# A change to a kernel

A Trainium2 kernel in raw Bass for eight cores. Each change is traced through the code before it is run; then its result is given, and at the end why.

## The inputs

From the reference program:

~~~python
kernel_name = 'mk_vit_tower_d1_tok_img4096_r4_a9e5e8'
~~~

The reference program's inputs, by name, type and shape, before any split over the cores:

~~~text
x: float32 [32, 64, 64, 2]
L0_tok_A_abslog: float32 [64, 64]
L0_tok_A_phase: float32 [64, 64]
L0_attn_Wq: float32 [1024, 4096]
L0_attn_Wk: float32 [1024, 1024]
L0_attn_Wv: float32 [1024, 1024]
L0_attn_Wo: float32 [4096, 1024]
L0_ffn_gate_w: float32 [8, 1024]
L0_ffn_base_w: float32 [1024, 1024]
L0_ffn_base_b: float32 [1024]
L0_ffn_lora_A: float32 [8, 16, 1024]
L0_ffn_lora_B: float32 [8, 1024, 16]
~~~

## The kernel

This version passes the check below. Parts that the changes do not touch are left out, as marked.

~~~python
from contextlib import ExitStack
import numpy as np
import concourse.bass as bass
from concourse import mybir
F32 = mybir.dt.float32
F16 = mybir.dt.float16
BF16 = mybir.dt.bfloat16
ALU = mybir.AluOpType
ACT = mybir.ActivationFunctionType
X = mybir.AxisListType.X
CORES = 8
P = 128
BATCH, POS, NST = 32, 64, 64
SEQS = BATCH // CORES
HID = 1024
HALF = HID // 2
TOK = SEQS * POS
TILES = TOK // P
KC = HID // P
HEADS, KVH, DH = 32, 8, 128
GRP = HEADS // KVH
H2 = GRP // 2
QW, KVW = GRP * DH, 2 * DH
GW = QW + KVW
STEPS = KVH * TILES
NE, RANK = 8, 16
ER = NE * RANK
AGW = ER + NE
PARTS = (F16, BF16)
SCORE = 1.0 / float(np.sqrt(DH))
LORA_SCALE = 2.0
EPS = 1e-5
BIG = 1e30
COARSE = 16
FINE = HID // COARSE
HH = P // NST
HJ = POS // HH
CHUNK = 8
CHUNKS = HJ // CHUNK
# ... lines 40 to 42 left out
PAIRS = KC // 2
AUX = ["ag"] + [("base", c) for c in range(KC)] + ["lb"]
AUX_PER_GROUP = 2
PIECES = []
for g in range(KVH):
    PIECES += [("w", g, i) for i in range(PAIRS)] + (AUX[(g - 2) * AUX_PER_GROUP:(g - 1) * AUX_PER_GROUP] if g > 1 else [])
SPLIT_BY = {a: k + 1 for k, a in enumerate(PIECES)}
POOLED = [a[0] != "w" or (a[1] > 1 and a[2] == PAIRS - 1) for a in PIECES]
STAGE = 6
SLOT = 2 * GW
WO_N = HEADS // 2
WO_RING = 6
WO_LAG = 4
WO_EARLY = 3
def wo_slot(m):
    return m % WO_EARLY if m < 3 * WO_EARLY else m % (2 * WO_EARLY)
def wo_before(m):
# ... lines 60 to 66 stand in the diff
def constants():
    p = np.arange(P)
    pos = p % POS
    inv = (1.0 / (np.float32(10000.0) ** (2.0 * np.arange(DH // 2, dtype=np.float32) / np.float32(DH)))).astype(np.float32)
    fr = pos[:, None].astype(np.float32) * inv[None, :]
    causal = pos[:, None] >= np.arange(POS)[None, :]
    s, t = p[:, None], p[None, :]
    mid = POS // 2 - 1
    cum = ((s % POS <= t % POS) * 1.0 - (s % POS <= mid) * 1.0) * (s // POS == t // POS) / 16.0
    mult = [FINE * a for a in range(COARSE)] + [1] + list(range(FINE))
    return {
        "ident": np.eye(P, dtype=np.float32),
        "rope": (np.sqrt(SCORE) * np.concatenate([np.cos(fr), np.sin(fr), -np.sin(fr)], axis=1)).astype(np.float32),
        "masks": np.concatenate([np.where(causal, 0.0, -BIG), (pos[:, None] <= np.arange(POS)[None, :]) * 1.0], axis=1).astype(np.float32),
        "cum": cum.astype(np.float32),
        "mult": np.broadcast_to(np.array(mult, np.float32), (P, len(mult))).copy(),
        "before": np.broadcast_to((np.arange(NE)[None, :] < np.arange(NE)[:, None]).astype(np.float32).reshape(1, NE * NE), (P, NE * NE)).copy(),
# ... lines 84 to 86 left out
class Region:
    def __init__(self, tensor, words):
        self.tensor, self.words, self.used = tensor, words, 0
    def take(self, *shape, dt=F32):
        n = int(np.prod(shape))
        w = n if dt == F32 else n // 2
        assert self.used + w <= self.words, (self.used, w, self.words)
        flat = self.tensor[:, self.used:self.used + w]
        self.used += w
        if dt != F32:
            flat = flat.bitcast(dt)
        names = "abcde"[:len(shape)]
        return flat.rearrange(f"p ({' '.join(names)}) -> p {' '.join(names)}", **dict(zip(names, shape)))
def positive(eng, sem, value):
    if value > 0:
        eng.wait_ge(sem, value)
def tokens_stage(nc, io, m):
    sem = m.sem
    params_in, mult_in, c_in = sem("params_in"), sem("mult_in"), sem("c_in")
    mult_kept, angles, rounds, coarse_turns, fine_turns = (sem("t_" + n) for n in
        ("mult_kept", "angles", "rounds", "coarse_turns", "fine_turns"))
    dec_arg, dec_done, mags, coarse_trig, fine_trig = (sem("t_" + n) for n in
# ... lines 109 to 115 stand in the diff
    params, cs = A.take(2, HJ), A.take(2, HJ, SEQS)
    mult = A.take(MC + FINE)
    u, small = A.take(HJ), A.take(11, HJ)
    t1, c1, d1, s1 = (A.take(HJ, MC) for _ in range(4))
    pre = A.take(HJ, COARSE)
    c2, d2, s2 = (A.take(HJ, FINE) for _ in range(3))
    prod, cf = A.take(2, HJ, SEQS), A.take(2, HJ, SEQS)
    B = Region(m.base, m.base_words)
    gre, gim = (B.take(HJ, SEQS, COARSE) for _ in range(2))
    q1, q4 = (B.take(CHUNK, SEQS, COARSE) for _ in range(2))
    q3, t2 = B.take(CHUNK, SEQS, COARSE), B.take(HJ, FINE)
    own = lambda hh: slice(hh * NST, (hh + 1) * NST)
    pH = lambda q, hh: m.bank[2 * (q % 2) + hh][own(hh)].rearrange("p (j c a) -> p j c a", j=CHUNK, c=SEQS)
# ... lines 129 to 136 left out
    fine_of = lambda x: x[:, MC:MC + FINE].unsqueeze(1).broadcast_to([P, CHUNK, FINE])
    coarse_of = lambda x: x[:, 0:MC].unsqueeze(1).broadcast_to([P, HJ, MC])
    la, ph = params[:, 0, :], params[:, 1, :]
    by_fine = lambda x, q: x[:, chunk(q)].unsqueeze(2).broadcast_to([P, CHUNK, FINE])
    by_coarse = lambda x: x.unsqueeze(2).broadcast_to([P, HJ, MC])
    outer = lambda ri, q: cf[:, ri, chunk(q)].unsqueeze(3).broadcast_to([P, CHUNK, SEQS, COARSE])
    inner = lambda tab, q: tab[:, chunk(q)].unsqueeze(2).broadcast_to([P, CHUNK, SEQS, COARSE])
    def multipliers(act):
        act.dma_start(mult, io["mult"]).then_inc(mult_in, 16)
    def sync(sp):
        sp.dma_start(params.rearrange("p a j -> p (a j)"), io["params"]).then_inc(params_in, 16)
        sp.dma_start(cs.rearrange("p r j c -> p (r j c)"), io["x"]).then_inc(c_in, 16)
    def decays(pool):
# ... lines 150 to 152 left out
        for q in range(CHUNKS):
            nc.gpsimd.tensor_tensor(d2[:, chunk(q), :], by_fine(la, q), fine_of(mult), ALU.mult).then_inc(dec_arg, 1)
    def factors(pool, q):
        pool.wait_ge(coeffs, 2)
        pool.wait_ge(pre_kept, 1)
        positive(pool, g_im, q)
# ... lines 159 to 166 left out
    def tensor(pe):
        for q in range(CHUNKS):
# ... lines 169 to 172 left out
            for hh in range(HH):
                positive(pe, m.h_copied[hh], q - 1)
            for jj in range(CHUNK):
                j = q * CHUNK + jj
                for i, (w, e) in enumerate(((gre, c2), (gim, s2))):
                    for hh in range(HH):
                        last = nc.tensor.matmul(pH(q, hh)[:, jj].rearrange("p c a -> p (c a)"), e[own(hh), j, :],
                                                w[own(hh), j].rearrange("p c a -> p (c a)"), start=(i == 0), stop=(i == 1),
                                                skip_group_check=True)
            last.then_inc(h_done, 1)
    a = nc.scalar.activation
    def keep_multipliers(act):
        act.wait_ge(mult_in, 16)
        a(multP, mult, ACT.Copy).then_inc(mult_kept, 1)
# ... lines 187 to 192 left out
    def round_fine(act, q):
        act.wait_ge(angles, q + 2)
        a(fineP[q], t2[:, chunk(q), :], ACT.Identity, bias=m.magic[:]).then_inc(rounds, 1)
# ... lines 196 to 202 left out
    def trig_coarse(act):
# ... lines 204 to 207 left out
        a(c1, c1, ACT.Sin, bias=m.halfpi[:], scale=-2 * PI).then_inc(coarse_trig, 1)
    def trig_fine(act, q):
        act.wait_ge(fine_turns, q + 1)
        a(c2[:, chunk(q), :], t2[:, chunk(q), :], ACT.Abs).then_inc(mags, 1)
# ... lines 212 to 215 left out
        a(cosP(q), c2[:, chunk(q), :], ACT.Sin, bias=m.halfpi[:], scale=-2 * PI).then_inc(fine_trig, 1)
    def keep_powers(act):
        act.wait_ge(powers_done, 1)
        a(pre, preP, ACT.Copy).then_inc(pre_kept, 1)
    def copied(q, hh):
        return m.hT[own(hh)].rearrange("p a (c j) -> p j c a", c=SEQS)[:, chunk(q)], pH(q, hh)
    def copy(act, q, hh):
        act.wait_ge(h_done, q + 1)
        dst, src = copied(q, hh)
        a(dst, src, ACT.Copy).then_inc(m.h_copied[hh], 1)
    def copy_dve(dve, q, hh):
        dve.wait_ge(h_done, q + 1)
        if q:
            dve.wait_ge(m.h_copied[hh], q)
        dst, src = copied(q, hh)
        nc.vector.tensor_copy(dst, src).then_inc(m.h_copied[hh], 1)
    def vector(dve):
# ... lines 233 to 241 left out
        def angle(q):
            v.tensor_tensor(t2[:, chunk(q), :], by_fine(u, q), fine_of(multP), ALU.mult).then_inc(angles, 1)
        def turn(q):
# ... lines 245 to 247 left out
            v.scalar_tensor_tensor(t, flat(fineP[q]), MAGIC, t, ALU.subtract, ALU.subtract).then_inc(fine_turns, 1)
# ... lines 249 to 255 left out
        def factor(q):
# ... lines 257 to 262 left out
            v.tensor_tensor(gre[:, chunk(q)], q1, q2P(q), ALU.subtract).then_inc(g_re, 1)
# ... lines 264 to 298 left out
        dve.wait_ge(fine_turns, CHUNKS)
# ... lines 300 to 323 left out
    return dict(multipliers=multipliers, sync=sync, decays=decays, factors=factors, tensor=tensor, keep_multipliers=keep_multipliers,
                round_coarse=round_coarse, round_fine=round_fine, decay_coarse=decay_coarse, decay_fine=decay_fine,
                trig_coarse=trig_coarse, trig_fine=trig_fine, keep_powers=keep_powers, copy=copy, copy_dve=copy_dve, vector=vector)
def norm_stage(nc, io, m):
    sem = m.sem
    rows_done, stats, var_ready, sd_ready, rs_ready, shift_ready, x_t, x_hi, x_lo = (sem("n_" + n) for n in
        ("rows_done", "stats", "var_ready", "sd_ready", "rs_ready", "shift_ready", "x_t", "x_hi", "x_lo"))
    xn_ready = [sem(f"n_xn_ready{t}") for t in range(TILES)]
    kept_rows = [sem(f"kept{t}") for t in range(TILES)]
    m.x_split = x_lo
    TURNS = COARSE // 4
    B = Region(m.base, m.base_words)
# ... lines 336 to 343 left out
    def rows(pe):
        for hh in range(HH):
            pe.wait_ge(m.h_copied[hh], CHUNKS)
# ... lines 347 to 354 left out
    def keep(act, t, i):
        act.wait_ge(rows_done, i + 1)
        dst, src = kept(t, i)
        nc.scalar.activation(dst, src, ACT.Copy).then_inc(kept_rows[t], 1)
# ... lines 359 to 369 left out
    def root(act):
        act.wait_ge(var_ready, 1)
        nc.scalar.activation(sd[:], mv[:, :, 1:2], ACT.Sqrt, bias=m.eps[:]).then_inc(sd_ready, 1)
    def normalise(dve):
# ... lines 374 to 379 left out
        for j in range(2):
            v.tensor_scalar(xn[:, 0, half(j)], m.ht[:, 0, half(j)], mv[:, 0, 0:1], rs[:, 0, :], ALU.subtract, ALU.mult).then_inc(xn_ready[0], 1)
    def normalise_act(act):
        act.wait_ge(shift_ready, 1)
        for j in range(2):
            nc.scalar.activation(xn[:, 1, half(j)], m.ht[:, 1, half(j)], ACT.Identity, bias=shift[:], scale=rs[:, 1, :]).then_inc(xn_ready[1], 1)
# ... lines 386 to 396 left out
    def high(act, j):
        for t in range(TILES):
            act.wait_ge(x_t, TILES * j + t + 1)
            nc.scalar.activation(columns(m.xh, t, j), features(t, j), ACT.Copy).then_inc(x_hi, 1)
    def low(dve, j):
        for t in range(TILES):
            dve.wait_ge(x_hi, TILES * j + t + 1)
            nc.vector.tensor_tensor(columns(m.xl, t, j), features(t, j), columns(m.xh, t, j), ALU.subtract).then_inc(x_lo, 1)
    return dict(rows=rows, keep=keep, moments=moments, variances=variances, root=root,
                normalise=normalise, normalise_act=normalise_act, transposes=transposes,
                high=high, low=low)
def weights_stage(nc, io, m):
# ... lines 409 to 414 stand in the diff
        if piece[0] == "w":
            _, g, i = piece
            dst = [m.Wg[g % 2][x][:, 2 * i:2 * i + 2, :].rearrange("p k n -> p (k n)") for x in range(2)]
            src = io["wqkv"][g, :, 2 * i * GW:(2 * i + 2) * GW]
        elif piece[0] == "base":
            c = piece[1]
            dst, src = [m.BT[x][:, c, :] for x in range(2)], io["base"][c]
        elif piece == "ag":
            dst, src = [m.AG[x].rearrange("p k n -> p (k n)") for x in range(2)], io["ag"]
        else:
            dst, src = m.LB, io["lb"]
        return ring[:, k % STAGE, 0:src.shape[-1]], dst, src
    def split(eng, count):
        positive(eng, w_pool, sum(POOLED[:max(count, 0)]))
        positive(eng, w_vec, count - sum(POOLED[:max(count, 0)]))
    def load(eng, k):
        staged, _, src = parts(k)
        split(eng, k - STAGE + 1)
# ... lines 433 to 452 stand in the diff
    wo_high, wo_low = sem("wo_high"), sem("wo_low")
    m.wo_used = sem("wo_used")
    N = 2 * HID
    D = Region(m.work, m.work_words)
    m.late = D.take(WO_EARLY, N)
    m.late_words = D.used
    early = Region(m.stage, STAGE * SLOT).take(WO_EARLY, N)
# ... lines 460 to 462 left out
    m.WoS = [[halves[i // per].take(N, dt=dt) for dt in PARTS] for i in range(WO_RING)]
    def low_done(eng, x):
        eng.wait_ge(wo_low, x + 1)
    def load(eng, x):
        slot, before = wo_slot(x), wo_before(x)
        if before is not None:
            low_done(eng, before)
        elif slot < WO_EARLY:
            m.weights_split(eng, len(PIECES))
        else:
            eng.wait_ge(m.o_copied, STEPS)
        turn = sum(wo_slot(y) == slot for y in range(x))
        eng.dma_start(slots[slot].rearrange("p (i n) -> p i n", i=2), io["wo"][x]).then_inc(wo_in[slot], 16)
    def high(act, x):
        slot = wo_slot(x)
        act.wait_ge(wo_in[slot], 16 * sum(wo_slot(y) == slot for y in range(x + 1)))
        if x < WO_RING:
            act.wait_ge(m.q_done, STEPS - TILES if x < per else STEPS)
        else:
            act.wait_ge(m.wo_used, x - WO_RING + 1)
        nc.scalar.activation(m.WoS[x % WO_RING][0], slots[slot], ACT.Copy).then_inc(wo_high, 1)
    def low(dve, x):
        slot, part = wo_slot(x), m.WoS[x % WO_RING]
        dve.wait_ge(wo_high, x + 1)
        nc.vector.tensor_tensor(part[1], slots[slot], part[0], ALU.subtract).then_inc(wo_low, 1)
    return dict(load=load, high=high, low=low, low_done=low_done)
def attention_stage(nc, io, m):
# ... lines 490 to 509 stand in the diff
    G, KRP, KDP = KG[:, 0:TILES, :], KG[:, TILES, :], KG[:, TILES + 1, :]
    SC = bank[6][:, 0:4 * POS].rearrange("p (j t) -> p j t", j=4)
    LT = bank[6][:, 4 * POS:].rearrange("p (h t) -> p h t", h=GRP)
    OP = [bank[i][:, 0:GRP * POS].rearrange("p (h t) -> p h t", h=GRP) for i in (7, 4)]
    own = lambda b: slice(b * POS, (b + 1) * POS)
    kv_done, kv_copied, q_done = sem("kv_done"), sem("kv_copied"), sem("q_done")
    qmax_ready, q_read, qexp_done, q_roped, qrs_ready, q_decayed = (sem(n) for n in
        ("qmax_ready", "q_read", "qexp_done", "q_roped", "qrs_ready", "q_decayed"))
    kmax_ready, kexp_done, k_terms, k_roped, krs_ready, k_decayed = (sem(n) for n in
        ("kmax_ready", "kexp_done", "k_terms", "k_roped", "krs_ready", "k_decayed"))
    kabs_done, knegexp_done, kln_done, gate_ready, G_done, eG_done = (sem(n) for n in
        ("kabs_done", "knegexp_done", "kln_done", "gate_ready", "G_done", "eG_done"))
    t_done, kt_done, qt_copied, kt_high, kt_copied, qt_low = (sem(n) for n in
        ("t_done", "kt_done", "qt_copied", "kt_high", "kt_copied", "qt_low"))
# ... lines 524 to 530 stand in the diff
    def run(even, odd, fns, beside):
        for n in range(STEPS + 3):
            for name, lag in (odd if n % 2 else even):
                if lag is None:
                    if n // TILES < KVH:
                        fns[name](n // TILES)
                elif 0 <= n - lag < STEPS:
                    fns[name](n - lag, (n - lag) % 2)
                beside(n, name)
    def constants_low(pool):
        pool.wait_ge(m.ident_in, 16)
# ... lines 542 to 547 stand in the diff
            tok = slice(t * P, (t + 1) * P)
            for c in chunks:
                wv = [m.Wg[g % 2][i][:, c, cols] for i in range(2)]
                mm(out, xh[:, c, tok], wv[0], start=(c == 0), stop=False, skip_group_check=True)
                mm(out, xh[:, c, tok], wv[1], start=False, stop=False, skip_group_check=True)
                last = mm(out, xl[:, c, tok], wv[0], start=False, stop=(c == KC - 1), skip_group_check=True)
# ... lines 554 to 559 stand in the diff
                    pe.wait_ge(m.x_split, TILES * (i // 2 + 1))
                last = project(KVP[:, t, :], g, t, slice(QW, GW), range(2 * i, 2 * i + 2))
            if PAIRS - 1 in pieces:
                last.then_inc(kv_done, 1)
        def kv_second(g):
            if g == 0:
# ... lines 566 to 573 left out
        def transposes(n, p):
            g, t = n // TILES, n % TILES
            pe.wait_ge(q_roped, n + 1)
            pe.wait_ge(q_decayed, n + 1)
            pe.wait_ge(k_roped, g + 1)
            pe.wait_ge(k_decayed, g + 1)
            positive(pe, qt_copied, 2 * n)
            positive(pe, kt_copied, n)
            positive(pe, qt_low, n)
            positive(pe, o_copied, n - 1)
            nc.tensor.transpose(KRP, KR[:, g % 2, t, :], ident[:])
            nc.tensor.transpose(KDP, KD[:, g % 2, t, :], ident[:]).then_inc(kt_done, 1)
            for h in range(GRP):
                nc.tensor.transpose(TQ[:, h, :], QR[:, p, h, :], ident[:])
            for h in range(GRP):
# ... lines 589 to 592 left out
        def q_first(n, p):
            if n >= 2:
                pe.wait_ge(q_read, n - 1)
                pe.wait_ge(qexp_done, n - 1)
            q(n, p, range(KC // 2))
        def q_fifth(n, p):
            q(n, p, [KC // 2])
        def q_sixth(n, p):
            q(n, p, [KC // 2 + 1])
# ... lines 602 to 612 stand in the diff
            positive(pe, pt_copied, n)
            mm(SC, m.identb[:], m.maskb[:].unsqueeze(1).broadcast_to([P, 4, POS]), start=True, stop=False, skip_group_check=True)
            pe.wait_ge(qt_copied, 2 * (n + 1))
            pe.wait_ge(qt_low, n + 1)
            pe.wait_ge(kt_copied, n + 1)
            for hp in range(H2):
                for b in range(2):
                    rows = lambda x: QT[:, x, b, 2 * hp:2 * hp + 2, :].rearrange("p h t -> p (h t)")
                    for i, (x, y) in enumerate(((0, 0), (0, 1), (1, 0))):
                        mm(SC[:, 2 * hp + b, :], rows(x), KRT[:, y, own(b)], start=False, stop=(i == 2), skip_group_check=True)
            for b in range(2):
                last = mm(LT[own(b)].rearrange("p h t -> p (h t)"), KDT[:, own(b)], ET[:, b].rearrange("p h t -> p (h t)"),
                          start=True, stop=True, skip_group_check=True)
            last.then_inc(sc_done, 1)
        def p_transpose(n, p):
            pe.wait_ge(p_ready, n + 1)
            for hp in range(H2):
                last = mm(LT[:, 2 * hp:2 * hp + 2, :].rearrange("p h t -> p (h t)"), PR[:, p, 2 * hp:2 * hp + 2, :].rearrange("p b t -> p (b t)"),
# ... lines 631 to 644 stand in the diff
        a = nc.scalar.activation
        def q_exp(n, p):
            act.wait_ge(q_done, n + 1)
            act.wait_ge(qmax_ready, n + 1)
            positive(act, q_decayed, n - 1)
            for h in range(GRP):
                last = a(E[:, p, h, :], QP[p][:, h * DH:(h + 1) * DH], ACT.Exp, bias=qnb[:, p, h:h + 1],
                         accum_out=qsum[:, p, h:h + 1])
            last.then_inc(qexp_done, 1)
        def s_exp(n, p):
            act.wait_ge(smax_ready, n + 1)
            positive(act, p_ready, n - 1)
            for j in range(4):
                last = a(Es[:, p, j, :], SC[:, j, :], ACT.Exp, bias=snb[:, p, j:j + 1], accum_out=ssum[:, p, j:j + 1])
            last.then_inc(sexp_done, 1)
        def kv_copy(g):
            act.wait_ge(kv_done, TILES * (g + 1))
# ... lines 662 to 669 stand in the diff
            a(kx, K[:, g % 2], ACT.Abs).then_inc(kabs_done, 1)
            act.wait_ge(kabs_done, g + 1)
            a(kx, kx, ACT.Exp, scale=-1.0).then_inc(knegexp_done, 1)
            act.wait_ge(knegexp_done, g + 1)
            a(kx, kx, ACT.Ln, bias=1.0).then_inc(kln_done, 1)
        def k_exp(g):
            act.wait_ge(kmax_ready, g + 1)
            positive(act, k_decayed, g)
            for t in range(TILES):
                last = a(Ek[:, t, :], K[:, g % 2, t, :], ACT.Exp, bias=knb[:, t:t + 1], accum_out=ksum[:, t:t + 1])
            last.then_inc(kexp_done, 1)
        def t_copy(n, p):
            act.wait_ge(kt_done, n + 1)
            positive(act, sc_done, n)
            a(KRT[:, 0, :], KRP, ACT.Copy)
            a(KDT, KDP, ACT.Copy).then_inc(kt_high, 1)
            act.wait_ge(t_done, n + 1)
            for src, dst in ((TQ, QT[:, 0]), (TE, ET)):
                a(dst.rearrange("p b h t -> p h b t"), src[:].rearrange("p h (b t) -> p h b t", b=2), ACT.Copy).then_inc(qt_copied, 1)
        def decays(g):
            act.wait_ge(G_done, g + 1)
            positive(act, q_decayed, TILES * (g - 1))
            positive(act, k_decayed, g)
# ... lines 693 to 707 stand in the diff
            for _ in range(len(dims) - len(table.shape)):
                table = table.unsqueeze(1)
            return table.broadcast_to(dims)
        cos, sines = rope[:, 0, :], rope[:, 1:3, :]
        def q_max(n, p):
            dve.wait_ge(q_done, n + 1)
            positive(dve, qexp_done, n - 1)
            v.tensor_reduce(qnb[:, p, :], QP[p][:].rearrange("p (h d) -> p h d", h=GRP), X, ALU.max, negate=True).then_inc(qmax_ready, 1)
        def q_rope(n, p):
            q4 = QP[p][:].rearrange("p (h x d) -> p h x d", h=GRP, x=2)
# ... lines 718 to 723 stand in the diff
            positive(dve, t_done, n - 1)
            v.tensor_tensor(QR[:, p].rearrange("p h d -> p (h d)"), t1[:].rearrange("p h x d -> p (h x d)"),
                            t2[:].rearrange("p h x d -> p (h x d)"), ALU.add).then_inc(q_roped, 1)
        def q_decay(n, p):
            g, t = n // TILES, n % TILES
            dve.wait_ge(qexp_done, n + 1)
# ... lines 730 to 732 left out
            positive(dve, t_done, n - 1)
            for h in range(GRP):
                last = v.scalar_tensor_tensor(QD[:, p, h, :], E[:, p, h, :], qrs[:, p, h:h + 1], eG[:, g % 2, t, :], ALU.mult, ALU.mult)
            last.then_inc(q_decayed, 1)
        def s_max(n, p):
            dve.wait_ge(sc_done, n + 1)
            positive(dve, sexp_done, n - 1)
            v.tensor_reduce(snb[:, p, :], SC, X, ALU.max, negate=True).then_inc(smax_ready, 1)
        def s_prob(n, p):
# ... lines 742 to 744 left out
            positive(dve, pt_done, n - 1)
            v.tensor_tensor(PR[:, p], Es[:, p], srs[:, p, :].unsqueeze(2).broadcast_to([P, 4, POS]), ALU.mult).then_inc(p_ready, 1)
        def k_rope(g):
            Kg = K[:, g % 2]
            k4 = Kg.rearrange("p t (x d) -> p t x d", x=2)
            dims = [P, TILES, 2, DH // 2]
            dve.wait_ge(kv_copied, g + 1)
# ... lines 752 to 766 stand in the diff
            dve.wait_ge(qt_copied, 2 * n + 1)
            v.tensor_tensor(QT[:, 1].rearrange("p b h t -> p h b t"), TQ[:].rearrange("p h (b t) -> p h b t", b=2),
                            QT[:, 0].rearrange("p b h t -> p h b t"), ALU.subtract).then_inc(qt_low, 1)
        def k_decay(g):
            dve.wait_ge(kexp_done, g + 1)
            dve.wait_ge(eG_done, g + 1)
            v.reciprocal(krs, ksum).then_inc(krs_ready, 1)
            dve.wait_ge(krs_ready, g + 1)
            positive(dve, t_done, TILES * (g - 1))
            for t in range(TILES):
                last = v.scalar_tensor_tensor(KD[:, g % 2, t, :], Ek[:, t, :], krs[:, t:t + 1], eGn[:, t, :], ALU.mult, ALU.mult)
# ... lines 778 to 790 stand in the diff
    D = Region(m.work, m.work_words)
    D.used = m.late_words
    xn, lw = D.take(TILES, HID), D.take(TILES, NE, RANK)
    x2h, x2l = D.take(TILES, KC, P, dt=F16), D.take(TILES, KC, P, dt=F16)
    lwh, lwl = D.take(TILES, P, dt=F16), D.take(TILES, P, dt=F16)
    st, mv, sd, rs = D.take(TILES, 2, 6), D.take(TILES, 2), D.take(TILES, 1), D.take(TILES, 1)
    carry = D.take(1)
    lg, ew, sel, rank, wf = (D.take(TILES, NE) for _ in range(5))
    gt, eq = D.take(TILES, NE, NE), D.take(TILES, NE, NE)
    top, ntop, wsum, wr = (D.take(TILES, 1) for _ in range(4))
# ... lines 801 to 804 left out
    y_done = [sem(f"y_done{t}") for t in range(TILES)]
    h2_ready, stats, var_ready, sd_ready, rs_ready, xn_ready, hb_ready = (sem("o_" + n) for n in
        ("h2_ready", "stats", "var_ready", "sd_ready", "rs_ready", "xn_ready", "hb_ready"))
    x_t, x_hi, x_lo, lg_done, top_ready, ew_ready, lw_ready, lw_t, lw_hi, lw_lo, f_done, fin_ready, out_done = (sem("o_" + n) for n in
        ("x_t", "x_hi", "x_lo", "lg_done", "top_ready", "ew_ready", "lw_ready", "lw_t", "lw_hi", "lw_lo", "f_done", "fin_ready", "out_done"))
    link, link2 = sem("o_link"), sem("o_link2")
    cols = lambda y: slice(y * HALF, (y + 1) * HALF)
    def project(pe, t, x, ys=(0, 1)):
        for y in ys:
            if x == 0:
# ... lines 815 to 817 left out
                else:
                    pe.wait_ge(m.qt_copied, 2 * STEPS)
                    pe.wait_ge(m.qt_low, STEPS)
                    pe.wait_ge(m.kv_copied, KVH)
            pe.wait_ge(m.o_copied, ((2 * x + 1) // GRP + 1) * TILES)
            wo["low_done"](pe, x)
            for i in range(2):
                head = 2 * x + i
                for part in range(2):
                    w = m.WoS[x % WO_RING][part][:, i * HID + y * HALF:i * HID + (y + 1) * HALF]
# ... lines 828 to 833 left out
    def x_transpose(pe, t):
        pe.wait_ge(xn_ready, t + 1)
        if t == 0:
            pe.wait_ge(m.pt_copied, STEPS)
            pe.wait_ge(m.kt_copied, STEPS)
        positive(pe, x_lo, t)
        for c in range(KC):
            last = nc.tensor.transpose(XT[c // 4][:, c % 4, :], xn[:, t, c * P:(c + 1) * P], m.ident[:])
        last.then_inc(x_t, 1)
    def gates(pe, t):
        pe.wait_ge(x_lo, t + 1)
        pe.wait_ge(h2_ready, t + 1)
        positive(pe, lw_ready, t)
        m.weights_split(pe, SPLIT_BY["ag"])
        for c in range(KC):
# ... lines 849 to 852 left out
    def base(pe, t, y):
        mm = nc.tensor.matmul
# ... lines 855 to 871 left out
    def root(act, t):
        act.wait_ge(var_ready, t + 1)
        nc.scalar.activation(sd[:, t, :], mv[:, t, 1:2], ACT.Sqrt, bias=m.eps[:]).then_inc(sd_ready, 1)
    def high(act, t):
        act.wait_ge(x_t, t + 1)
        for j in range(2):
            nc.scalar.activation(x2h[:, t, 4 * j:4 * j + 4, :], XT[j], ACT.Copy).then_inc(x_hi, 1)
    def weigh(act, t):
        act.wait_ge(top_ready, t + 1)
        nc.scalar.activation(ew[:, t, :], lg[:, t, :], ACT.Exp, bias=ntop[:, t, :]).then_inc(ew_ready, 1)
    def lw_high(act, t):
        act.wait_ge(lw_t, t + 1)
        nc.scalar.activation(lwh[:, t, :], LWT[:, 0:P], ACT.Copy).then_inc(lw_hi, 1)
# ... lines 885 to 897 left out
    def normalise(dve, t):
# ... lines 899 to 902 left out
        v.tensor_scalar(xn[:, t, :], m.ht[:, t, :], mv[:, t, 0:1], rs[:, t, :], ALU.subtract, ALU.mult).then_inc(xn_ready, 1)
    def add_bias(pool, t):
        pool.wait_ge(xn_ready, t + 1)
        nc.gpsimd.tensor_tensor(m.ht[:, t, :], m.ht[:, t, :], m.bias[:], ALU.add).then_inc(hb_ready, 1)
    def low(dve, t):
        for j in range(2):
            dve.wait_ge(x_hi, 2 * t + j + 1)
            last = v.tensor_tensor(x2l[:, t, 4 * j:4 * j + 4, :], XT[j], x2h[:, t, 4 * j:4 * j + 4, :], ALU.subtract)
        last.then_inc(x_lo, 1)
    def gating(dve, t):
# ... lines 913 to 921 left out
        me, other = l.unsqueeze(2).broadcast_to([P, NE, NE]), l.unsqueeze(1).broadcast_to([P, NE, NE])
# ... lines 923 to 925 left out
        step(v.tensor_tensor(eq[:, t], eq[:, t], m.before[:], ALU.mult))
# ... lines 927 to 929 left out
    def weights(dve, t):
# ... lines 931 to 940 left out
        v.tensor_tensor(lw[:, t], LG[:, 0:ER].rearrange("p (e r) -> p e r", e=NE), wf[:, t, :].unsqueeze(2).broadcast_to([P, NE, RANK]),
                        ALU.mult).then_inc(lw_ready, 1)
    def lw_low(dve, t):
        dve.wait_ge(lw_hi, t + 1)
        v.tensor_tensor(lwl[:, t, :], LWT[:, 0:P], lwh[:, t, :], ALU.subtract).then_inc(lw_lo, 1)
# ... lines 946 to 951 left out
    def store(eng, t):
        for y in range(2):
            eng.wait_ge(fin_ready, 2 * t + y + 1)
            eng.dma_start(io["out"][t * P:(t + 1) * P, cols(y)], m.ht[:, t, cols(y)]).then_inc(out_done, 16)
    def stored(eng):
        eng.wait_ge(out_done, 16 * 2 * TILES)
    return dict(project=project, x_transpose=x_transpose, gates=gates, base=base, lw_transpose=lw_transpose, lora=lora,
                           root=root, high=high, weigh=weigh, lw_high=lw_high, residual=residual, normalise=normalise,
                           add_bias=add_bias, low=low, gating=gating, weights=weights, lw_low=lw_low, finish=finish,
                           store=store, stored=stored)
def build(nc, io):
    with ExitStack() as ctx:
# ... lines 964 to 970 stand in the diff
        m.oT_words = m.sb("oT", [P, TILES * HEADS * P // 2])
        m.Wg = [[r.take(KC, GW, dt=dt) for dt in PARTS] for r in (Region(w, KC * GW) for w in m.Wg_words)]
        base = Region(m.base, m.base_words)
        m.BT = [base.take(KC, HID, dt=dt) for dt in PARTS]
        m.hT = Region(m.oT_words, COARSE * SEQS * HJ).take(COARSE, SEQS * HJ)
        m.oT = m.oT_words[:].bitcast(BF16).rearrange("p (t h n) -> p t h n", t=TILES, h=HEADS)
        m.ht = m.sb("h_rows", [P, TILES, HID])
        m.xh, m.xl = m.sb("x_high", [P, KC, TOK], F16), m.sb("x_low", [P, KC, TOK], F16)
        m.AG = [m.sb(f"ag_part{i}", [P, KC, AGW], dt)[:] for i, dt in enumerate(PARTS)]
# ... lines 980 to 986 stand in the diff
        tok = tokens_stage(nc, io, m)
        norm = norm_stage(nc, io, m)
        m.q_done = None
        wts = weights_stage(nc, io, m)
        att = attention_stage(nc, io, m)
        wo = wo_weights_stage(nc, io, m)
        out = output_stage(nc, io, m, wo)
        highs, lows, aside = {}, {}, []
        for g in range(2, KVH):
# ... lines 996 to 1002 stand in the diff
        wo_lows = {(STEPS - 2, "kr"): [0], (STEPS - 1, "qd"): [1], (STEPS - 1, "sp"): [2], (STEPS, "sm"): [3], (STEPS + 1, "ptm"): [4, 5]}
        block = ctx.enter_context(nc.Block())
        @block.sync
        def _(sp):
            tok["sync"](sp)
            sp.dma_start(m.ident[:], io["ident"]).then_inc(m.ident_in, 16)
            for k in range(PAIRS):
# ... lines 1010 to 1020 stand in the diff
                out["store"](sp, t)
            out["stored"](sp)
        @block.gpsimd
        def _(pool):
            tok["decays"](pool)
# ... lines 1026 to 1033 stand in the diff
                out["add_bias"](pool, t)
        @block.tensor
        def _(pe):
            tok["tensor"](pe)
            pe.wait_ge(m.ident_in, 16)
            norm["rows"](pe)
# ... lines 1040 to 1048 left out
            out["gates"](pe, 0)
# ... lines 1050 to 1054 left out
            out["gates"](pe, 1)
# ... lines 1056 to 1060 left out
        def _(act):
# ... lines 1062 to 1068 left out
            for q in range(2, CHUNKS):
# ... lines 1070 to 1074 left out
            for q in range(2, CHUNKS):
                tok["trig_fine"](act, q)
            act.preload_act_table_set("sqrt_and_others")
            for q in range(CHUNKS):
                tok["copy"](act, q, 0)
                if q < CHUNKS // 2:
                    tok["copy"](act, q, 1)
                wts["high"](act, q)
# ... lines 1083 to 1087 left out
            norm["high"](act, 0)
            norm["high"](act, 1)
# ... lines 1090 to 1110 left out
        def _(dve):
# ... lines 1112 to 1137 left out
            dve.wait_ge(late_in, 32)
# ... lines 1139 to 1152 left out
def kernel(x, L0_tok_A_abslog, L0_tok_A_phase, L0_attn_Wq, L0_attn_Wk, L0_attn_Wv, L0_attn_Wo, L0_ffn_gate_w, L0_ffn_base_w,
# ... lines 1154 to 1176 left out
    io = {k: nc.dram_tensor(f"in_{k}", a.shape, mybir.dt.from_np(a.dtype), kind="ExternalInput").ap() for k, a in maps[0].items()}
    io["out"] = nc.dram_tensor("out_rows", (TOK, HID), F32, kind="ExternalOutput").ap()
# ... lines 1179 to 1183 left out
~~~

## The check

Each version is built for the chip and then run in the instruction-level simulator with its race detector on. The run must end, and the outputs must be finite and agree with the reference within bounds. A version can fail by a data race, a semaphore race, a deadlock, NaN or inf, wrong values, a read of memory that it has not written, or a refusal by the build. The simulator fills memory that was never written with NaN and refuses most reads of bytes that still belong to an earlier tile.

## Change 1, to the kernel above

~~~diff
--- before.py
+++ after.py
@@ -60,7 +60,7 @@
     return max((x for x in range(m) if wo_slot(x) == wo_slot(m)), default=None)
 WO_AHEAD = 4
 WO_TAIL = {(-1, "t"): [(0, 0, 0)], (0, "kvB"): [(0, 0, 1)], (0, "t"): [(0, 1, 0), (0, 1, 1)], (0, "s"): [(0, 2, 0), (0, 2, 1)],
-           (0, "v"): [(0, 3, 0)], (1, "qa"): [(0, 3, 1)], (1, "pt"): [(1, 0, 0), (1, 0, 1)]}
+           (0, "G"): [(0, 3, 0)], (1, "v"): [(0, 3, 1)], (1, "pt"): [(1, 0, 0), (1, 0, 1)]}
 WO_ORDER = []
 for x in range(WO_AHEAD, WO_N + WO_LAG):
     WO_ORDER += ([(1, x - WO_LAG)] if x > WO_AHEAD else []) + ([(0, x)] if x < WO_N else [])
@@ -109,7 +109,7 @@
         ("dec_arg", "dec_done", "mags", "coarse_trig", "fine_trig"))
     link, powers_done, pre_kept, coeffs, fine_re, fine_im, q3_ready, g_pool, g_re, g_im = (sem("t_" + n) for n in
         ("link", "powers_done", "pre_kept", "coeffs", "fine_re", "fine_im", "q3_ready", "g_pool", "g_re", "g_im"))
-    h_done = sem("h_done")
+    m.h_done = h_done = sem("h_done")
     m.h_copied = [sem(f"h_copied{hh}") for hh in range(HH)]
     m.tokens_made = g_im
     A = Region(m.work, m.work_words)
@@ -409,6 +409,9 @@
     sem = m.sem
     w_in = [sem(f"w_in{i}") for i in range(STAGE)]
     w_high, w_pool, w_vec = sem("w_high"), sem("w_pool"), sem("w_vec")
+    cast_in = [sem(f"cast_in{i}") for i in range(len(AUX))]
+    highs_by = lambda k: sum(a[0] == "w" for a in PIECES[:k + 1])
+    loaded = lambda eng, k: eng.wait_ge(w_in[k % STAGE], 16 * (k // STAGE + 1))
     ring = Region(m.stage, STAGE * SLOT).take(STAGE, SLOT)
     def parts(k):
         piece = PIECES[k]
@@ -433,20 +436,28 @@
         eng.dma_start(staged, src).then_inc(w_in[k % STAGE], 16)
     def high(act, k):
         staged, dst, _ = parts(k)
-        act.wait_ge(w_in[k % STAGE], 16 * (k // STAGE + 1))
-        if PIECES[k][0] == "w":
-            positive(act, m.q_done, (PIECES[k][1] - 1) * TILES)
+        loaded(act, k)
+        positive(act, m.q_done, (PIECES[k][1] - 1) * TILES)
         nc.scalar.activation(dst[0], staged, ACT.Copy).then_inc(w_high, 1)
+    def cast(pool, i):
+        _, dst, src = parts(SPLIT_BY[AUX[i]] - 1)
+        if i == 0:
+            pool.wait_ge(m.h_done, CHUNKS)
+        nc.gpsimd.dma_start(dst[0], src).then_inc(cast_in[i], 16)
     def low_pool(pool, k):
         staged, dst, _ = parts(k)
-        pool.wait_ge(w_high, k + 1)
+        if PIECES[k][0] == "w":
+            pool.wait_ge(w_high, highs_by(k))
+        else:
+            loaded(pool, k)
+            pool.wait_ge(cast_in[AUX.index(PIECES[k])], 16)
         nc.gpsimd.tensor_tensor(dst[1], staged, dst[0], ALU.subtract).then_inc(w_pool, 1)
     def low(dve, k):
         staged, dst, _ = parts(k)
-        dve.wait_ge(w_high, k + 1)
+        dve.wait_ge(w_high, highs_by(k))
         nc.vector.tensor_tensor(dst[1], staged, dst[0], ALU.subtract).then_inc(w_vec, 1)
     m.weights_split = split
-    return dict(load=load, high=high, low=low, low_pool=low_pool)
+    return dict(load=load, high=high, low=low, low_pool=low_pool, cast=cast)
 def wo_weights_stage(nc, io, m):
     sem = m.sem
     wo_in = [sem(f"wo_in{i}") for i in range(2 * WO_EARLY)]
@@ -490,20 +501,21 @@
     sem, bank = m.sem, m.bank
     ident, rope, masks, cum, xh, xl = m.ident, m.rope, m.masks, m.cum, m.xh, m.xl
     W = Region(m.work, m.work_words)
-    KV = W.take(2, TILES, KVW)
-    K, V = KV[:, :, :, 0:DH], KV[:, :, :, DH:KVW]
+    K, VS = W.take(2, TILES, DH), W.take(2, 2, TILES, DH, dt=F16)
     kx, gate, Ek, eGn = (W.take(TILES, DH) for _ in range(4))
+    gateS = W.take(2, TILES, DH, dt=F16)
     eG, KR, KD = (W.take(2, TILES, DH) for _ in range(3))
-    kt1, kt2 = (W.take(TILES, 2, DH // 2) for _ in range(2))
+    kt1 = W.take(TILES, 2, DH // 2)
     qnb, qsum, qrs = (W.take(2, GRP) for _ in range(3))
     knb, ksum, krs = (W.take(TILES) for _ in range(3))
     snb, ssum, srs = (W.take(2, 4) for _ in range(3))
     E, QR, QD = (W.take(2, GRP, DH) for _ in range(3))
     t1, t2 = (W.take(GRP, 2, DH // 2) for _ in range(2))
+    kt2 = t2[:, 0:TILES]
     QT, ET = W.take(2, 2, GRP, POS, dt=F16), W.take(2, GRP, POS)
     KRT, KDT = W.take(2, P, dt=F16), W.take(P)
     Es, PR = (W.take(2, 4, POS) for _ in range(2))
-    PT = W.take(2, H2 * P)
+    PT, PTS = W.take(H2 * P), W.take(2, 2, H2 * P, dt=F16)
     QP, KVP = bank[0:2], bank[2][:].rearrange("p (t d) -> p t d", t=TILES)
     TQ, TE = (bank[i][:].rearrange("p (h d) -> p h d", h=GRP) for i in (3, 4))
     KG = bank[5][:].rearrange("p (i d) -> p i d", i=4)
@@ -524,7 +536,9 @@
     sc_done, smax_ready, sexp_done, srs_ready, p_ready = (sem(n) for n in
         ("sc_done", "smax_ready", "sexp_done", "srs_ready", "p_ready"))
     pt_done, pt_copied, o_done, o_copied = (sem(n) for n in ("pt_done", "pt_copied", "o_done", "o_copied"))
-    mask_ready = sem("mask_ready")
+    mask_ready, v_low, gate_high, gate_low, pt_high, pt_low = (sem(n) for n in
+        ("mask_ready", "v_low", "gate_high", "gate_low", "pt_high", "pt_low"))
+    m.mask_ready = mask_ready
     m.kv_copied, m.q_done, m.o_copied, m.q_read, m.qexp_done, m.qt_copied = (
         kv_copied, q_done, o_copied, q_read, qexp_done, qt_copied)
     m.kt_copied, m.pt_copied, m.qt_low = kt_copied, pt_copied, qt_low
@@ -542,6 +556,7 @@
         nc.gpsimd.tensor_copy(m.identb[:], ident[:]).then_inc(mask_ready, 1)
         pool.wait_ge(m.consts_in, 48)
         nc.gpsimd.tensor_copy(m.maskb[:], masks[:, 0, :]).then_inc(mask_ready, 1)
+        nc.gpsimd.tensor_copy(m.cumh[:], cum).then_inc(mask_ready, 1)
     def tensor(pe, beside):
         mm = nc.tensor.matmul
         def project(out, g, t, cols, chunks):
@@ -554,6 +569,7 @@
             return last
         def kv(g, t, pieces=range(PAIRS)):
             positive(pe, kv_copied, g)
+            positive(pe, v_low, g)
             for i in pieces:
                 m.weights_split(pe, SPLIT_BY[("w", g, i)])
                 if g == 0 and t == 0:
@@ -602,11 +618,16 @@
         def q_last(n, p):
             q(n, p, range(KC - 2, KC)).then_inc(q_done, 1)
         def cumulate(g):
-            pe.wait_ge(gate_ready, g + 1)
+            if g == 0:
+                pe.wait_ge(mask_ready, 3)
+            pe.wait_ge(gate_high, g + 1)
+            pe.wait_ge(gate_low, g + 1)
             positive(pe, eG_done, g)
             positive(pe, kt_copied, TILES * g)
-            mm(G.rearrange("p t d -> p (t d)"), cum[:], gate[:].rearrange("p t d -> p (t d)"), start=True, stop=True,
-               skip_group_check=True).then_inc(G_done, 1)
+            for x in range(2):
+                last = mm(G.rearrange("p t d -> p (t d)"), m.cumh[:], gateS[:, x].rearrange("p t d -> p (t d)"), start=(x == 0), stop=(x == 1),
+                          skip_group_check=True)
+            last.then_inc(G_done, 1)
         def scores(n, p):
             if n == 0:
                 pe.wait_ge(mask_ready, 2)
@@ -631,14 +652,17 @@
                           ident[:], start=False, stop=True, is_transpose=True, skip_group_check=True)
             last.then_inc(pt_done, 1)
         def values(n, p):
-            pe.wait_ge(pt_copied, n + 1)
+            pe.wait_ge(pt_high, n + 1)
+            pe.wait_ge(pt_low, n + 1)
             positive(pe, o_copied, n)
-            for b in range(2):
-                mm(OP[b].rearrange("p h t -> p (h t)"), V[own(b), (n // TILES) % 2, n % TILES, :], PT[own(b), p, :],
-                   start=True, stop=True, skip_group_check=True).then_inc(o_done, 1)
+            for i, (x, y) in enumerate(((0, 0), (1, 0), (0, 1))):
+                for b in range(2):
+                    last = mm(OP[b].rearrange("p h t -> p (h t)"), VS[own(b), (n // TILES) % 2, x, n % TILES, :], PTS[own(b), p, y, :],
+                              start=(i == 0), stop=(i == 2), skip_group_check=True)
+            last.then_inc(o_done, 1)
         pe.wait_ge(m.consts_in, 48)
-        run([("kvB", None), ("qa", 0), ("q5", 0), ("t", 1), ("q6", 0), ("pt", 2), ("qc", 0), ("s", 1), ("G", None), ("v", 2)],
-            [("qa", 0), ("q5", 0), ("q6", 0), ("qc", 0), ("t", 1), ("pt", 2), ("kvA", None), ("kvR", None), ("s", 1), ("v", 2)],
+        run([("kvB", None), ("v", 3), ("qa", 0), ("q5", 0), ("t", 1), ("q6", 0), ("pt", 2), ("qc", 0), ("s", 1), ("G", None)],
+            [("qa", 0), ("v", 3), ("q5", 0), ("q6", 0), ("qc", 0), ("t", 1), ("pt", 2), ("kvA", None), ("kvR", None), ("s", 1)],
             {"kvA": kv_first, "kvR": kv_first_rest, "kvB": kv_second, "qa": q_first, "G": cumulate, "q5": q_fifth, "q6": q_sixth, "qc": q_last, "t": transposes,
              "s": scores, "pt": p_transpose, "v": values}, beside)
     def scalar(act, beside):
@@ -662,8 +686,17 @@
             if g >= 2:
                 act.wait_ge(k_roped, g - 1)
                 act.wait_ge(gate_ready, g - 1)
-                act.wait_ge(o_done, 2 * TILES * (g - 1))
-            a(KV[:, g % 2], KVP, ACT.Copy).then_inc(kv_copied, 1)
+                act.wait_ge(o_done, TILES * (g - 1))
+            a(K[:, g % 2], KVP[:, :, 0:DH], ACT.Copy)
+            a(VS[:, g % 2, 0], KVP[:, :, DH:KVW], ACT.Copy).then_inc(kv_copied, 1)
+        def gate_halves(g):
+            act.wait_ge(gate_ready, g + 1)
+            positive(act, G_done, g)
+            a(gateS[:, 0], gate, ACT.Copy).then_inc(gate_high, 1)
+        def p_high(n, p):
+            act.wait_ge(pt_copied, n + 1)
+            positive(act, o_done, n - 1)
+            a(PTS[:, p, 0, :], PT, ACT.Copy).then_inc(pt_high, 1)
         def gates(g):
             act.wait_ge(kv_copied, g + 1)
             positive(act, gate_ready, g)
@@ -693,15 +726,15 @@
             a(eG[:, g % 2], G, ACT.Exp)
             a(eGn, G, ACT.Exp, scale=-1.0).then_inc(eG_done, 1)
         def o_copy(n, p):
-            act.wait_ge(o_done, 2 * (n + 1))
+            act.wait_ge(o_done, n + 1)
             g, t = n // TILES, n % TILES
             for b in range(2):
                 dst = m.oT[:, :, g * GRP:(g + 1) * GRP, (2 * t + b) * HJ:(2 * t + b + 1) * HJ]
                 last = a(dst, OP[b].rearrange("p h (x j) -> p x h j", x=HH), ACT.Copy, scale=0.5)
             last.then_inc(o_copied, 1)
-        run([("kvc", None), ("kg", None), ("tc", 1), ("ke", None), ("qe", 0), ("d", None), ("o", 2), ("se", 1)],
-            [("tc", 1), ("qe", 0), ("o", 2), ("se", 1)],
-            {"kvc": kv_copy, "kg": gates, "ke": k_exp, "d": decays, "qe": q_exp, "tc": t_copy, "se": s_exp, "o": o_copy}, beside)
+        run([("kvc", None), ("kg", None), ("tc", 1), ("gh", None), ("ke", None), ("ph", 2), ("qe", 0), ("d", None), ("o", 3), ("se", 1)],
+            [("tc", 1), ("qe", 0), ("ph", 2), ("o", 3), ("se", 1)],
+            {"gh": gate_halves, "ph": p_high, "kvc": kv_copy, "kg": gates, "ke": k_exp, "d": decays, "qe": q_exp, "tc": t_copy, "se": s_exp, "o": o_copy}, beside)
     def vector(dve, beside):
         v = nc.vector
         def rope_tab(table, dims):
@@ -718,6 +751,7 @@
             dims = [P, GRP, 2, DH // 2]
             dve.wait_ge(qexp_done, n + 1)
             positive(dve, q_roped, n)
+            dve.wait_ge(k_roped, n // TILES + 1)
             v.tensor_tensor(t1[:], q4, rope_tab(cos, dims), ALU.mult)
             v.tensor_tensor(t2[:, :, ::-1, :], q4, rope_tab(sines, dims), ALU.mult).then_inc(q_read, 1)
             dve.wait_ge(q_read, n + 1)
@@ -752,15 +786,25 @@
             positive(dve, kexp_done, g)
             v.tensor_reduce(knb, Kg, X, ALU.max, negate=True).then_inc(kmax_ready, 1)
             positive(dve, k_roped, g)
+            positive(dve, q_roped, TILES * g)
             v.tensor_tensor(kt1[:], k4, rope_tab(cos, dims), ALU.mult)
             v.tensor_tensor(kt2[:, :, ::-1, :], k4, rope_tab(sines, dims), ALU.mult).then_inc(k_terms, 1)
             dve.wait_ge(k_terms, g + 1)
             positive(dve, t_done, TILES * (g - 1))
             v.tensor_tensor(KR[:, g % 2].rearrange("p t d -> p (t d)"), kt1[:].rearrange("p t x d -> p (t x d)"),
                             kt2[:].rearrange("p t x d -> p (t x d)"), ALU.add).then_inc(k_roped, 1)
+            positive(dve, o_done, TILES * (g - 1))
+            v.tensor_tensor(VS[:, g % 2, 1], KVP[:, :, DH:KVW], VS[:, g % 2, 0], ALU.subtract).then_inc(v_low, 1)
             dve.wait_ge(kln_done, g + 1)
+            positive(dve, gate_low, g)
+            v.scalar_tensor_tensor(gate, Kg, 0.0, kx, ALU.min, ALU.subtract).then_inc(gate_ready, 1)
+        def gate_rest(g):
+            dve.wait_ge(gate_high, g + 1)
             positive(dve, G_done, g)
-            v.scalar_tensor_tensor(gate, Kg, 0.0, kx, ALU.min, ALU.subtract).then_inc(gate_ready, 1)
+            v.tensor_tensor(gateS[:, 1], gate, gateS[:, 0], ALU.subtract).then_inc(gate_low, 1)
+        def p_low(n, p):
+            dve.wait_ge(pt_high, n + 1)
+            v.tensor_tensor(PTS[:, p, 1, :], PT, PTS[:, p, 0, :], ALU.subtract).then_inc(pt_low, 1)
         def t_low(n, p):
             dve.wait_ge(kt_high, n + 1)
             v.tensor_tensor(KRT[:, 1, :], KRP, KRT[:, 0, :], ALU.subtract).then_inc(kt_copied, 1)
@@ -778,13 +822,13 @@
             last.then_inc(k_decayed, 1)
         def pt_mask(n, p):
             dve.wait_ge(pt_done, n + 1)
-            positive(dve, o_done, 2 * (n - 1))
-            v.scalar_tensor_tensor(PT[:, p, :].rearrange("p (h t) -> p h t", h=GRP), LT, BIG,
+            positive(dve, pt_low, n)
+            v.scalar_tensor_tensor(PT.rearrange("p (h t) -> p h t", h=GRP), LT, BIG,
                                    masks[:, 1, :].unsqueeze(1).broadcast_to([P, GRP, POS]), ALU.min, ALU.mult).then_inc(pt_copied, 1)
         dve.wait_ge(m.consts_in, 48)
-        run([("kr", None), ("ptm", 2), ("tl", 1), ("qm", 0), ("sm", 1), ("qr", 0), ("kd", None), ("qd", 0), ("sp", 1)],
-            [("qm", 0), ("ptm", 2), ("tl", 1), ("qr", 0), ("qd", 0), ("sm", 1), ("sp", 1)],
-            {"kr": k_rope, "kd": k_decay, "qm": q_max, "qr": q_rope, "qd": q_decay, "sm": s_max, "sp": s_prob, "ptm": pt_mask, "tl": t_low}, beside)
+        run([("kr", None), ("ptm", 2), ("tl", 1), ("gl", None), ("qm", 0), ("pl", 2), ("sm", 1), ("qr", 0), ("kd", None), ("qd", 0), ("sp", 1)],
+            [("qm", 0), ("ptm", 2), ("tl", 1), ("qr", 0), ("pl", 2), ("qd", 0), ("sm", 1), ("sp", 1)],
+            {"gl": gate_rest, "pl": p_low, "kr": k_rope, "kd": k_decay, "qm": q_max, "qr": q_rope, "qd": q_decay, "sm": s_max, "sp": s_prob, "ptm": pt_mask, "tl": t_low}, beside)
     return dict(tensor=tensor, scalar=scalar, vector=vector, constants_low=constants_low)
 def output_stage(nc, io, m, wo):
     sem, bank = m.sem, m.bank
@@ -964,7 +1008,7 @@
         m = Names()
         m.sb = lambda name, shape, dt=F32: ctx.enter_context(nc.sbuf_tensor(name, shape, dt))
         m.sem = lambda name: ctx.enter_context(nc.semaphore(name))
-        m.work_words, m.base_words = 11264, KC * HID
+        m.work_words, m.base_words = 11320, KC * HID
         m.work, m.base = m.sb("work", [P, m.work_words]), m.sb("base_parts", [P, m.base_words])
         m.stage = m.sb("stage", [P, STAGE * SLOT])
         m.Wg_words = [m.sb(f"group{i}", [P, KC * GW]) for i in range(2)]
@@ -980,7 +1024,9 @@
         m.LB = [m.sb(f"lb_part{i}", [P, HID], dt)[:] for i, dt in enumerate(PARTS)]
         m.ident, m.rope, m.masks = m.sb("ident", [P, P]), m.sb("rope", [P, 3, DH // 2]), m.sb("masks", [P, 2, POS])
         m.identb, m.maskb = m.sb("ident_bf16", [P, P], BF16), m.sb("mask_bf16", [P, POS], BF16)
-        m.cum, m.before, m.bias = m.sb("cum", [P, P]), m.sb("before", [P, NE, NE]), m.sb("bias", [P, HID])
+        m.cumh = m.sb("cum_f16", [P, P], F16)
+        m.before, m.bias = m.sb("before", [P, NE, NE]), m.sb("bias", [P, HID])
+        m.cum = m.bias[:, 0:P]
         m.eps, m.halfpi, m.magic = m.sb("eps", [P, 1]), m.sb("halfpi", [P, 1]), m.sb("magic", [P, 1])
         m.bank = [ctx.enter_context(nc.psum_tensor(f"bank{i}", [P, HALF], F32)) for i in range(8)]
         m.consts_in, m.ident_in, late_in, small = m.sem("consts_in"), m.sem("ident_in"), m.sem("late_in"), m.sem("small")
@@ -996,7 +1042,7 @@
             n = (g - 1) * TILES
             w = [SPLIT_BY[("w", g, i)] - 1 for i in range(PAIRS)]
             aux = [k for k in range(w[-1] + 1, w[-1] + 1 + AUX_PER_GROUP) if k < len(PIECES) and PIECES[k][0] != "w"]
-            highs.update({(n - 1, "o"): w[:1], (n - 1, "se"): w[1:2], (n, "se"): w[2:], (n + 1, "qe"): aux})
+            highs.update({(n - 1, "o"): w[:1], (n - 1, "se"): w[1:2], (n, "se"): w[2:]})
             lows.update({(n - 1, "sm"): w[:1], (n, "kr"): w[1:2], (n, "sp"): w[2:3]})
             aside += [(n + 1, w[3])] + [(n + 2, k) for k in aux]
         wo_highs = {(STEPS - 2, "kg"): [0], (STEPS - 2, "se"): [1], (STEPS - 1, "tc"): [2], (STEPS - 1, "se"): [3], (STEPS, "tc"): [4], (STEPS, "se"): [5]}
@@ -1010,11 +1056,12 @@
                 wts["load"](sp, k)
             sp.dma_start(m.rope[:].rearrange("p a b -> p (a b)"), io["rope"]).then_inc(m.consts_in, 16)
             sp.dma_start(m.masks[:].rearrange("p a b -> p (a b)"), io["masks"]).then_inc(m.consts_in, 16)
-            sp.dma_start(m.cum[:], io["cum"]).then_inc(m.consts_in, 16)
+            sp.dma_start(m.cum, io["cum"]).then_inc(m.consts_in, 16)
             sp.dma_start(m.before[:].rearrange("p a b -> p (a b)"), io["before"]).then_inc(late_in, 16)
-            sp.dma_start(m.bias[:], io["base_b"].rearrange("(a n) -> a n", a=1).broadcast_to([P, HID])).then_inc(late_in, 16)
             for k in range(PAIRS, len(PIECES)):
                 wts["load"](sp, k)
+            sp.wait_ge(m.mask_ready, 3)
+            sp.dma_start(m.bias[:], io["base_b"].rearrange("(a n) -> a n", a=1).broadcast_to([P, HID])).then_inc(late_in, 16)
             for x in range(WO_N):
                 wo["load"](sp, x)
             for t in range(TILES):
@@ -1026,8 +1073,14 @@
             for q in range(CHUNKS):
                 tok["factors"](pool, q)
             att["constants_low"](pool)
+            for i in range(AUX_PER_GROUP):
+                wts["cast"](pool, i)
             for n, k in aside:
                 pool.wait_ge(m.q_done, n + 1)
+                if PIECES[k][0] != "w":
+                    i = AUX.index(PIECES[k]) + AUX_PER_GROUP
+                    if i < len(AUX):
+                        wts["cast"](pool, i)
                 wts["low_pool"](pool, k)
             pool.wait_ge(late_in, 32)
             for t in range(TILES):
~~~

### Trace

1. The diff, hunk by hunk.
- WO_TAIL: moves three tail projections to the keys (0,"G") and (1,"v").
- tokens: exposes `m.h_done`.
- weights: adds `cast_in` and `highs_by`. High parts of AUX pieces now come from a casting Pool DMA, and `w_high` counts only "w" pieces.
- attention buffers: `K`, `VS`, `gateS`, single `PT`, `PTS`; `kt2` aliases `t2`.
- semaphores: `v_low`, `gate_high`, `gate_low`, `pt_high`, `pt_low`; a third `mask_ready` increment for `cumh`.
- PE: split `cumulate` and `values` (three products each), `o_done` one per step, "v" lag 2 to 3.
- ACT: `gate_halves`, `p_high`, "o" lag 2 to 3.
- DVE: `v_low`, `gate_rest`, `p_low`, changed `pt_mask`.
- build: `work_words` 11320, `cum` inside `bias`, the bias load moved, casts on Pool.

2. Space in `work`, in words.
- K 512, VS 512, four tiles 1024, gateS 256, eG/KR/KD 1536, kt1 256: 4096.
- Statistics 24+6+24: 4150. E/QR/QD 3072: 7222. t1/t2 1024: 8246.
- QT 512, ET 512, KRT 128, KDT 128: 9526. Es/PR 1024: 10550. PT 256, PTS 512: 11318.

This is at most 11320. In SBUF, `work` grows 224 bytes per partition, `cumh` adds 256, and the removed `cum` gives back 512, so the total shrinks.

3. WO_TAIL keys. `beside(n, name)` sits at the level of the name loop, so "G" at n=16 fires even though its function is skipped. "v" exists in the odd list at n=17. The last `values(15)` runs at n=18, inside `range(STEPS + 3)`. The keys are met.

4. AUX casts. fp32 to fp16 in a DMA issued from GpSimd is allowed: the Trainium skill ties casting DMAs to the software descriptor path. `low_pool` waits for `loaded` and for `cast_in[i]` at 16 before subtracting. Each cast has its own semaphore, so no count mixes. AUX has 10 entries; casts 0 and 1 go out early, and the aside loop issues index+2 up to 9. Every piece is cast once and before its low part.

5. Is the early cast of ("base",0) safe? It writes `BT[0][:, 0, :]`, words 0 to 511 of `m.base`. `pool.wait_ge(m.h_done, CHUNKS)` orders it behind the PE reads of `gre`. `norm_stage` also builds `B = Region(m.base, m.base_words)`, but its takes are left out. If its scratch begins at word 0, the DMA is unordered against it. This remains a possible race that the printed lines do not settle.

6. `cum` in `bias`. The SP load writes it, Pool waits for `consts_in` at 48 and copies it to `cumh`, and SP waits `m.mask_ready` at 3 before loading `bias`. The values are 0 and ±1/16, exact in fp16. This is closed by that wait.

7. Single `PT`. `pt_mask(n)` waits `pt_low` at n, so `p_low(n-1)` is done, and that itself waited for `pt_high`. `PTS[:, p]` is rewritten after `o_done` reaches n-1, meaning `values(n-2)` has finished. The counts agree with one `o_done` per step.

8. `kt2` on `t2`. `k_rope(g)` waits `q_roped` at 2g before writing, and `q_rope` waits `k_roped` at n//2+1. Both directions are guarded. `gate` is rewritten after `gate_low` g, and `gateS` after `G_done` g.

9. Accumulation in `values`. The two `b` products open groups in banks 7 and 4, different banks, so the interleaved starts do not clear each other's written bits.

10. The shifted lags need the queue order run by hand. Bank 4 holds both `TE` and `OP[1]`, so `transposes` contains the unchanged line `positive(pe, o_copied, n - 1)`. Before the change, "o" had lag 2, so `o_copy(n-2)` ran in ACT iteration n, one iteration ahead of `transposes(n)` at lag 1 in iteration n+1. Now `o_copy(n-2)` runs in iteration n+1. Does it still come ahead of whatever ACT must wait for?

11. First trips.
- Iteration 1: PE `transposes(0)`, with `o_copied` target -1, no wait; ACT `t_copy(0)` proceeds.
- Iteration 2: `transposes(1)`, target 0, no wait; ACT `t_copy(1)` proceeds. "o" gives step -1 and is skipped.
- Iteration 3, PE odd list: `qa`, `v`, `q5`, `q6`, `qc`, `t`, and so on. `values(0)` needs `pt_high` and `pt_low` at 1, both from iteration 2 (ACT "ph" 0, DVE "pl" 0), so `o_done` reaches 1. Then `transposes(2)` waits for `o_copied` >= 1.
- Iteration 3, ACT odd list: `[("tc", 1), ("qe", 0), ("ph", 2), ("o", 3), ("se", 1)]`. The first entry is `t_copy(2)`, which opens with `act.wait_ge(kt_done, n + 1)`, that is 3.

12. Who gives each value? The third `kt_done` is posted only by `nc.tensor.transpose(KDP, ...).then_inc(kt_done, 1)` inside `transposes(2)`, after its `o_copied` wait. The first `o_copied` is posted only by `o_copy(0)`, at "o" in ACT iteration 3, behind `t_copy(2)` on the same queue. PE waits for ACT's later instruction and ACT waits for PE's blocked one. No `beside` work posts either semaphore, since those hooks run weight splits and projections.

13. Is this a matter of timing? `o_copy(0)` has no earlier call: step 0 with lag 3 occurs only at n=3. Neither wait can be met otherwise, so it closes on every schedule. The even list has the same shape at iteration 4: "tc" stands ahead of "o", with `transposes(3)` needing `o_copied` at 2. A middle trip, n=8, repeats it with `t_copy(7)` ahead of `o_copy(5)` and a target of 6.

14. Remaining places, briefly. `kv` waits `v_low` g, posted in `k_rope(g-1)`, and `o_done` 2(g-1) comes from `values(2g-3)` in PE iteration 2g, ahead of "qa". Neither adds a cycle. `highs_by` matches the ACT order of "w" pieces.

15. Weighing. The cycle between `transposes(2)` and `t_copy(2)` is certain from the printed lines; the possible overlap of the early ("base",0) cast with the norm scratch depends on lines left out. The forecast is a stall in attention iteration 3, with PE waiting on `o_copied` and ACT on `kt_done`.

Verdict before the run: it deadlocks (chance of passing: 4 in 100).

### Result

The version deadlocked.

~~~text
DeadlockException: Deadlock detected!
simulate(): machine quiescent with 29 timeline(s) still parked — deadlock:
  core 0 I-262: parked on SemWait { wait: SyncWait { sync_type: semaphore, id: 164, ant_name: Some("q_done"), wait_mode: sem_ge_imm, wait_value: Some(5), wait_reg: None }, receive_overhead_ns: 8 }
  core 0 I-3096: parked on SemWait { wait: SyncWait { sync_type: semaphore, id: 184, ant_name: Some("kt_done"), wait_mode: sem_ge_imm, wait_value: Some(3), wait_reg: None }, receive_overhead_ns: 4 }
  core 0 I-4041: parked on SemWait { wait: SyncWait { sync_type: semaphore, id: 194, ant_name: Some("pt_done"), wait_mode: sem_ge_imm, wait_value: Some(2), wait_reg: None }, receive_overhead_ns: 11 }
  core 0 I-840: parked on SemWait { wait: SyncWait { sync_type: semaphore, id: 197, ant_name: Some("o_copied"), wait_mode: sem_ge_imm, wait_value: Some(1), wait_reg: None }, receive_overhead_ns: 29 }
  core 0 I-91: parked on SemWait { wait: SyncWait { sync_type: semaphore, id
~~~

## Trying a fix

Steps 11 to 13 found this cycle. PE I-840 is parked on `o_copied` at 1 in `transposes(2)`, and I-3096 is ACT on `kt_done` at 3 in `t_copy(2)`. The repair keeps lag 3 and places `o` ahead of `tc` in both ACT lists.

~~~diff
--- before.py
+++ after.py
@@ -733,6 +733,6 @@
                 last = a(dst, OP[b].rearrange("p h (x j) -> p x h j", x=HH), ACT.Copy, scale=0.5)
             last.then_inc(o_copied, 1)
-        run([("kvc", None), ("kg", None), ("tc", 1), ("gh", None), ("ke", None), ("ph", 2), ("qe", 0), ("d", None), ("o", 3), ("se", 1)],
-            [("tc", 1), ("qe", 0), ("ph", 2), ("o", 3), ("se", 1)],
+        run([("kvc", None), ("kg", None), ("o", 3), ("tc", 1), ("gh", None), ("ke", None), ("ph", 2), ("qe", 0), ("d", None), ("se", 1)],
+            [("o", 3), ("tc", 1), ("qe", 0), ("ph", 2), ("se", 1)],
             {"gh": gate_halves, "ph": p_high, "kvc": kv_copy, "kg": gates, "ke": k_exp, "d": decays, "qe": q_exp, "tc": t_copy, "se": s_exp, "o": o_copy}, beside)
     def vector(dve, beside):
~~~

In iteration n, `o_copy(n-3)` needs only `values(n-3)`, which PE issues before `transposes(n-2+1)`; its `pt_high` and `pt_low` come from iteration n-1. The hook (n-1, "o") also moves earlier, but its `q_done` comes from `qc`, ahead of `t` in the odd list, and the order of "w" pieces stays. The remaining risk is the early cast of ("base", 0) against norm scratch in left-out lines; the deadlocked run named no such race. Chance of passing: 77 in 100.

The patched version passed the check.

The pass confirms that putting "o" ahead of "tc" frees both queues (not run on a chip). This cures the fault; every wait stays. The hook at (n - 1, "o") moves along, so the high part `w[:1]` now stands ahead of "tc". The edits to the two lists were tested only together. The forecast's remark on norm scratch rested on left-out lines.

## Why change 1 failed

The rule is the code's: on in-order queues, an entry must not stand ahead of one that its own producer waits for. Before the change lag 2 protected the same "tc" before "o": `o_copy(0)` ran in iteration 2, `transposes(2)` in iteration 3. The Trainium skill's page on debugging hangs names unsatisfiable semaphore waits as a cause, so a chip would hang too (not run).

The trace in hindsight. The trace's verdict was right; steps 10 to 13 decide it, and their trips recount correctly. Two phrases in step 1 are false. "moves three tail projections": only two move, `(0, 3, 0)` and `(0, 3, 1)`; the "pt" entry is unchanged. "split `cumulate` and `values` (three products each)": `cumulate` loops `for x in range(2)`, so it has two; `values` has three per `b`. The total of 11318 words holds. Step 3 rested on left-out lines for the base of the keys, and step 12 for the `beside` hooks. Step 5's doubt concerns lines the repair leaves alone: the patched version has the same early cast, and the race detector let it through, which leaves the chip open.

To carry over. When a pipelined stage's lag grows, list for each in-order queue what stands ahead of that stage in the same iteration, and check whether the other engine's producer for that earlier entry waits on the delayed stage's semaphore.
